# Order of the mask and score matmuls in the two PSUM bank pairs of the attention inner loop, with their accumulate flags, waits and semaphore increments

A Trainium2 kernel in raw Bass, reviewed for correctness before it was run.

## The reference

~~~python
import numpy as np
import jax
import jax.numpy as jnp
def _softmax(x, axis=-1):
    return jax.nn.softmax(x, axis=axis)
def _gelu(x):
    return jax.nn.gelu(x, approximate=True)
def _silu(x):
    return jax.nn.silu(x)
def _sigmoid(x):
    return jax.nn.sigmoid(x)
def _layernorm(x, axis=-1, eps=1e-05):
    m = jnp.mean(x, axis=axis, keepdims=True)
    v = jnp.var(x, axis=axis, keepdims=True)
    return (x - m) / jnp.sqrt(v + eps)
def _scatter_add(tgt, idx, src, axis=0):
    return tgt.at[idx].add(src)
def _segment_sum(src, seg, n):
    return jax.ops.segment_sum(src, seg, n)
kernel_name = 'mk_seq_postln_d1_jaxref_r4_88f30e'
def setup_inputs(seed: int=0):
    np.random.seed(seed)
    _w = jnp.asarray
    def _L0_attn_setup():
        import jax, jax.numpy as jnp
        import numpy as np
        import math
        DIM = 256
        NUM_HEADS = 16
        HEAD_DIM = DIM // NUM_HEADS
        MAX_BIAS = 8.0
        SCALE = HEAD_DIM ** (-0.5)
        def _alibi_slopes(n):
            def pow2(n):
                start = 2.0 ** (-2.0 ** (-(math.log2(n) - 3)))
                return [start * start ** i for i in range(n)]
            if math.log2(n).is_integer():
                return pow2(n)
            c = 2 ** math.floor(math.log2(n))
            return pow2(c) + _alibi_slopes(2 * c)[0::2][:n - c]
        def _rotate_half(t):
            t1, t2 = jnp.split(t, 2, axis=-1)
            return jnp.concatenate([-t2, t1], axis=-1)
        key = jax.random.key(seed)
        k1, k2, k3, k4 = jax.random.split(key, 4)
        B, N, C = (2, 512, DIM)
        x = jax.random.normal(k1, (B, N, C), dtype=jnp.float32)
        qkv_w = jax.random.normal(k2, (3 * C, C), dtype=jnp.float32) * C ** (-0.5)
        proj_w = jax.random.normal(k3, (C, C), dtype=jnp.float32) * C ** (-0.5)
        proj_b = jax.random.normal(k4, (C,), dtype=jnp.float32) * 0.01
        slopes = jnp.asarray(np.array(_alibi_slopes(NUM_HEADS), dtype=np.float32))
        return {'x': x, 'qkv_w': qkv_w, 'proj_w': proj_w, 'proj_b': proj_b, 'slopes': slopes}
    _L0_attn_in = _L0_attn_setup()
    def _L0_ffn_setup():
        import jax, jax.numpy as jnp
        import numpy as np
        E = 8
        K = 2
        key = jax.random.key(seed)
        ks = jax.random.split(key, 8)
        B, T, d = (4, 512, 256)
        h = 4 * d // E
        s = 0.02
        X = jax.random.normal(ks[0], (B, T, d), jnp.float32)
        routing_W = jax.random.normal(ks[1], (E, d), jnp.float32) * s
        expert_bias = jnp.zeros((E,), jnp.float32)
        sW1 = jax.random.normal(ks[2], (d, h), jnp.float32) * s
        sb1 = jnp.zeros((h,), jnp.float32)
        sW2 = jax.random.normal(ks[3], (h, d), jnp.float32) * s
        sb2 = jnp.zeros((d,), jnp.float32)
        rW1 = jax.random.normal(ks[4], (E, d, h), jnp.float32) * s
        rb1 = jnp.zeros((E, h), jnp.float32)
        rW2 = jax.random.normal(ks[5], (E, h, d), jnp.float32) * s
        rb2 = jnp.zeros((E, d), jnp.float32)
        return dict(X=X, routing_W=routing_W, expert_bias=expert_bias, sW1=sW1, sb1=sb1, sW2=sW2, sb2=sb2, rW1=rW1, rb1=rb1, rW2=rW2, rb2=rb2)
    _L0_ffn_in = _L0_ffn_setup()
    _d = {'L0_attn_x': _L0_attn_in['x'], 'L0_attn_qkv_w': _L0_attn_in['qkv_w'], 'L0_attn_proj_w': _L0_attn_in['proj_w'], 'L0_attn_proj_b': _L0_attn_in['proj_b'], 'L0_attn_slopes': _L0_attn_in['slopes'], 'L0_ffn_routing_W': _L0_ffn_in['routing_W'], 'L0_ffn_expert_bias': _L0_ffn_in['expert_bias'], 'L0_ffn_sW1': _L0_ffn_in['sW1'], 'L0_ffn_sb1': _L0_ffn_in['sb1'], 'L0_ffn_sW2': _L0_ffn_in['sW2'], 'L0_ffn_sb2': _L0_ffn_in['sb2'], 'L0_ffn_rW1': _L0_ffn_in['rW1'], 'L0_ffn_rb1': _L0_ffn_in['rb1'], 'L0_ffn_rW2': _L0_ffn_in['rW2'], 'L0_ffn_rb2': _L0_ffn_in['rb2']}
    _x0 = _d['L0_attn_x']
    _d['L0_attn_x'] = jax.random.normal(jax.random.fold_in(jax.random.key(seed), 1), (16, 512, 256), dtype=_x0.dtype)
    del _x0
    return _d
def reference(L0_attn_x, L0_attn_qkv_w, L0_attn_proj_w, L0_attn_proj_b, L0_attn_slopes, L0_ffn_routing_W, L0_ffn_expert_bias, L0_ffn_sW1, L0_ffn_sb1, L0_ffn_sW2, L0_ffn_sb2, L0_ffn_rW1, L0_ffn_rb1, L0_ffn_rW2, L0_ffn_rb2):
    def _L0_attn_ref(x, qkv_w, proj_w, proj_b, slopes):
        import jax, jax.numpy as jnp
        import numpy as np
        import math
        DIM = 256
        NUM_HEADS = 16
        HEAD_DIM = DIM // NUM_HEADS
        MAX_BIAS = 8.0
        SCALE = HEAD_DIM ** (-0.5)
        def _alibi_slopes(n):
            def pow2(n):
                start = 2.0 ** (-2.0 ** (-(math.log2(n) - 3)))
                return [start * start ** i for i in range(n)]
            if math.log2(n).is_integer():
                return pow2(n)
            c = 2 ** math.floor(math.log2(n))
            return pow2(c) + _alibi_slopes(2 * c)[0::2][:n - c]
        def _rotate_half(t):
            t1, t2 = jnp.split(t, 2, axis=-1)
            return jnp.concatenate([-t2, t1], axis=-1)
        B, N, C = x.shape
        H, D = (NUM_HEADS, HEAD_DIM)
        qkv = (x @ qkv_w.T).reshape(B, N, 3, H, D).transpose(2, 0, 3, 1, 4)
        q, k, v = (qkv[0], qkv[1], qkv[2])
        inv_freq = 1.0 / 10000.0 ** (jnp.arange(0, D, 2, dtype=jnp.float32) / D)
        freqs = jnp.arange(N, dtype=jnp.float32)[:, None] * inv_freq[None, :]
        sin = jnp.tile(jnp.sin(freqs), (1, 2))
        cos = jnp.tile(jnp.cos(freqs), (1, 2))
        q = q * cos + _rotate_half(q) * sin
        k = k * cos + _rotate_half(k) * sin
        attn = jnp.einsum('bhqd,bhkd->bhqk', q, k) * SCALE
        pos = jnp.arange(N, dtype=jnp.float32)
        diff = pos[None, :] - pos[:, None]
        diff = jnp.where(diff > 0, 0.0, diff)
        alibi = diff[None, :, :] * slopes[:, None, None] * MAX_BIAS
        attn = attn + alibi[None]
        w = jax.nn.softmax(attn, axis=-1)
        out = jnp.einsum('bhqk,bhkd->bhqd', w, v)
        out = out.transpose(0, 2, 1, 3).reshape(B, N, C)
        return out @ proj_w.T + proj_b
    def _L0_ffn_ref(X, routing_W, expert_bias, sW1, sb1, sW2, sb2, rW1, rb1, rW2, rb2):
        import jax, jax.numpy as jnp
        import numpy as np
        E = 8
        K = 2
        B, T, d = X.shape
        shared = jax.nn.silu(X @ sW1 + sb1) @ sW2 + sb2
        logits = jnp.einsum('btd,ed->bte', X, routing_W) + expert_bias
        activation = jnp.sqrt(jax.nn.softplus(logits))
        top_vals, top_idx = jax.lax.top_k(activation, K)
        combine = jnp.sum(jax.nn.one_hot(top_idx, E, dtype=X.dtype) * top_vals[..., None], axis=-2)
        Xf = X.reshape(-1, d)
        cf = combine.reshape(-1, E)
        hdn = jax.nn.silu(jnp.einsum('nd,edh->enh', Xf, rW1) + rb1[:, None, :])
        y = jnp.einsum('enh,ehd->end', hdn, rW2) + rb2[:, None, :]
        routed = jnp.einsum('ne,end->nd', cf, y).reshape(B, T, d)
        return shared + routed
    x = L0_attn_x
    x = _layernorm(x + _L0_attn_ref(x, L0_attn_qkv_w, L0_attn_proj_w, L0_attn_proj_b, L0_attn_slopes), axis=-1)
    x = _layernorm(x + _L0_ffn_ref(x, L0_ffn_routing_W, L0_ffn_expert_bias, L0_ffn_sW1, L0_ffn_sb1, L0_ffn_sW2, L0_ffn_sb2, L0_ffn_rW1, L0_ffn_rb1, L0_ffn_rW2, L0_ffn_rb2), axis=-1)
    return x
_drawn_inputs = setup_inputs
def setup_inputs(seed=0):
    import zlib
    import numpy as np
    out = dict(_drawn_inputs(seed))
    spreads = {'L0_ffn_expert_bias': (0.0, 0.1),
     'L0_ffn_sb1': (0.0, 0.732),
     'L0_ffn_sb2': (0.0, 0.1),
     'L0_ffn_rb1': (0.0, 0.501),
     'L0_ffn_rb2': (0.0, 0.1)}
    factors = {'L0_attn_proj_b': 4.119}
    for name, (base, spread) in spreads.items():
        noise = np.random.default_rng([zlib.crc32(name.encode()), seed]).standard_normal(out[name].shape)
        drawn = base * np.exp(spread * noise) if base else spread * noise
        out[name] = jnp.asarray(drawn.astype(out[name].dtype))
    for name, factor in factors.items():
        out[name] = (out[name] * factor).astype(out[name].dtype)
    return out
~~~

## The kernel before

This version passed the check below.

Parts that the change does not touch are left out, as marked.

~~~python
from contextlib import ExitStack
import numpy as np
import concourse.bass as bass
from concourse import mybir
ALU = mybir.AluOpType
ACT = mybir.ActivationFunctionType
F32 = mybir.dt.float32
BF16 = mybir.dt.bfloat16
F16 = mybir.dt.float16
F32R = mybir.dt.float32r
U32 = mybir.dt.uint32
AX = mybir.AxisListType.X
NB, T, C = 16, 512, 256
H, D = 16, 16
E = 8
NC = NB * 32
LAG = 14
APART = tuple(range(32))
PV = (1, 3)
EPS = 1e-5
NBOUND = 7
SWAP = [(i // 16) * 16 + (i % 16 + 8) % 16 for i in range(32)]
QK = ((-23, -22), (-18, -17), (-11, -7), (-5, -1))
SHUFFLE = (2, 2, 2, 5)
ROPE = (1, 1, 1, 2, 2)
PARTS_OUT = 5
V = ((11, 12), (17, 19))
XT_LOAD = -41
X_LOAD = 43
ASSEMBLE = -4
M_SPLIT, M_OUT, M_IN = (-1, -1, 2)
EVAC = 24
SUMS_OUT, SUMS_IN, RECIP, REC_OUT, REC_IN, SCALE = (1, 2, 5, 5, 6, 8)
PAIR = 9
BIASX, LAST_BIASX = 56, 48
PROJ = ((61, 61), (62, 65))
RESIDUAL = (61, 65)
VAR1 = 66
NORM1 = (68, 68)
TURN = (69, 71)
ROUTE = 72
LOGITS = 73
LOGITS_ADD = 73
TOP2 = (74, 75)
RANK = 77
PLACE = 77
TABLE = (77, 78, 79, 80, 81, 82)
SCATTER = (78, 79, 80, 81, 82, 83, 84, 84)
UP = (76, 77)
GATE = 85
DOWN = (87, 88)
BASE_OUT = 97
EXPS = 76
SOFTPLUS = (78, 99)
POW = 104
LAST_EXPS, LAST_SOFTPLUS, LAST_POW = (76, (77, 78), 79)
LOADB, TURNB, UPB, GATEB, DOWNB, STOREB = (-3, 0, 1, 2, 3, 4)
GROUPS = (6, 6, 2)
BLOCKS_AT = ((90, 4.0, 25, 252, 4.0), (92, 2.0, 27, 148, 2.0), (104, 1.25, 15, 128, 3.0))
FINALS_AT = ((278, 13, 6, 356, 13), (158, 7, 6, 214, 7), (138, 4, 2, 300, 6))
DENSE = 2
DENSE_AT = ((96, 1.75), (80, 1))
LOADD, GATED, DOWND = (-16, 1, 2)
WEIGHTS, VAR3, NORM3, OUTD = (-1, 24, 26, 27)
BASE_IN, GATHER, ADD, VAR2, NORM2, OUT = range(6)
FINAL_STEPS = ((-1, (1, 2, 2, 4), (3, 4, 5, 6), 6, 8, 9), (2, (0, 1, 3, 4), (6, 7, 8, 9), 9, 10, 11))
LATE, PREP, PADS = (14, (21, 23, 25, 27), 43)
WARM = (5, 6, 4, 4, 5)
NG = 3
NX = 4
LEAD = D - 1
FIRST, LAST = -36, NC + 200
SPARSE = NB - DENSE
ROWS = 256
REGION = ROWS + 512 * max(GROUPS)
ALL_GROUPS = GROUPS + (1,) * DENSE
GROUP_OF = [g for g, n in enumerate(ALL_GROUPS) for _ in range(n)]
LAST_OF = [sum(ALL_GROUPS[:g + 1]) - 1 for g in range(len(ALL_GROUPS))]
NBLOCKS = [4 * n + E - 1 for n in GROUPS]
FIRST_BLOCK = [sum(NBLOCKS[:g]) for g in range(len(GROUPS) + 1)]
JMAX, TMAX = max(NBLOCKS), 2 * max(GROUPS)
BLOCK_OF = {32 * LAST_OF[g] + (at + int(j * per) if j < n else at2 + int((j - n) * per2)): FIRST_BLOCK[g] + j
            for g, (at, per, n, at2, per2) in enumerate(BLOCKS_AT) for j in range(NBLOCKS[g])}
FINAL_OF = {32 * LAST_OF[g] + (at + int(k * per) if k < n else at2 + int((k - n) * per2)): LAST_OF[g] + 1 - GROUPS[g] + k
            for g, (at, per, n, at2, per2) in enumerate(FINALS_AT) for k in range(GROUPS[g])}
NGG, NGL = 3, 9
FIRST_LATE = 4 * GROUPS[0]
DENSE_OF = {32 * (SPARSE + k) + at + int(x * per): E * k + x for k, (at, per) in enumerate(DENSE_AT) for x in range(E)}
BANK = ([(("down", j), DOWN[j], DOWN[j]) for j in range(2)] + [(("qk", i), QK[i][0], QK[i][-1]) for i in range(4)]
# ... lines 90 to 93 left out
BANKB = [(("downb", 0), DOWNB), (("upb", 0), UPB), (("turnb", 0), TURNB)]
def due(s, at):
    b, r = divmod(s - at, 32)
    return b if r == 0 and 0 <= b < NB else -1
def group_due(s, at, last):
    b = due(s, at)
    if b in LAST_OF and b < SPARSE:
        return LAST_OF.index(b)
    b = due(s, last)
    return LAST_OF.index(b) if b >= SPARSE else -1
def loads(first, ahead, after):
    at = {n: s for s, n in first.items()}
    slots = {}
    for n in sorted(at):
        slots.setdefault(max([at[n] + ahead] + ([at[n - 4] + after] if n > 3 else [])), []).append(n)
    return slots
LOAD_BLOCKS, LOAD_EXPERTS = loads(BLOCK_OF, LOADB, DOWNB), loads(DENSE_OF, LOADD, DOWND)
def block_due(s, at):
    return BLOCK_OF.get(s - at, -1)
def final_due(s, step, t=0):
    for kind, steps in enumerate(FINAL_STEPS):
        at = steps[step][t] if step in (GATHER, ADD) else steps[step]
        b = FINAL_OF.get(s - at, -1)
        if b >= 0 and (b >= GROUPS[0]) == (kind == 1):
            return b
    return -1
def gathered(k):
    if k < FIRST_LATE:
        return k % NGG, k // NGG + 1
    i, n = (k - FIRST_LATE) % NGL, (k - FIRST_LATE) // NGL + 1
    return i, n + (len(range(i, FIRST_LATE, NGG)) if i < NGG else 0)
def dense_due(s, at):
    return DENSE_OF.get(s - at, -1)
def last_due(s, at):
    return next((k for k in range(DENSE) if s == 32 * (SPARSE + k) + DENSE_AT[k][0] + at), -1)
def bank_uses():
    left, uses, G = [0] * NG, [0] * NG, {}
    for s in range(FIRST, LAST):
        order = [(job, due(s, at), s + end - at) for job, at, end in BANK
                 if 0 <= due(s, at) < (SPARSE if job[0] == "rank" else NB)]
        order += [(("upd", 0), dense_due(s, 0), s)] if dense_due(s, 0) >= 0 else []
        order += [(job, block_due(s, at), s) for job, at in BANKB if block_due(s, at) >= 0]
        for job, n, end in order:
# ... lines 137 to 143 left out
def _build(nc, ctx, A, out):
    def sb(name, shape, dt=F32):
        return ctx.enter_context(nc.sbuf_tensor(name, shape, dt))
    def ps(name, shape, dt=F32):
        return ctx.enter_context(nc.psum_tensor(name, shape, dt))
    def dr(name, shape, dt):
        return nc.dram_tensor(name, shape, dt, kind="Internal").ap()
    def sem(name):
        return ctx.enter_context(nc.semaphore(name))
    qa = [sb(f"qa{i}", [128, 2, T]) for i in range(4)]
    ka = [sb(f"ka{i}", [128, 2, T]) for i in range(4)]
    ee = sb("ee", [128, 2, 7, T])
    vv = [sb(f"vv{i}", [128, LEAD + 4 * (D + 1) + 1, H]) for i in range(2)]
    xT = [sb(f"xT{i}", [128, 2, T]) for i in range(2)]
# ... lines 158 to 289 left out
    G = bank_uses()
    SETS = 6
    GROUP_OF_BLOCK = [g for g, n in enumerate(NBLOCKS) for _ in range(n)]
# ... lines 293 to 308 left out
    def query_rows(e, g, some):
        q_ = d_part[g // 4 % 2][0, 4 * (g % 4):4 * (g % 4) + 4]
        for a in some:
# ... lines 312 to 315 left out
            r0 = 64 * a + 32
            e.dma_start(qa[g % 4][r0:r0 + 16, :, :], q_[a::2, :, 1, :].rearrange("a d t -> d a t")).then_inc(qk_in[g % 4], 16)
    block = ctx.enter_context(nc.Block())
    @block.sync
    def _(e):
# ... lines 321 to 334 left out
        def parts_out(b, i):
# ... lines 336 to 340 left out
            e.dma_start(d_part[b % 2][side].rearrange("h d p t -> (h d) p t")[128 * half_:128 * half_ + 128],
                        parts_q if 4 * b + i == 1 else parts[:, :, :]).then_inc(p_w if 4 * b + i else p_k0, 16)
        def key_rows(g):
            k_ = d_part[g // 4 % 2][1, 4 * (g % 4):4 * (g % 4) + 4]
            for c in range(2):
                r0 = 64 * c
                e.dma_start(ka[g % 4][r0:r0 + 32, :, :], k_[c::2].rearrange("a d p t -> (d p) a t")).then_inc(qk_in[g % 4], 16)
                e.dma_start(ka[g % 4][r0 + 32:r0 + 48, :, :], k_[c::2, :, 0, :].rearrange("a d t -> d a t")
                            ).then_inc(qk_in[g % 4], 16)
        def assemble(g):
            if g > 3:
                e.wait_ge(s_t, 16 * (g - 3))
            if g == 1:
                e.wait_ge(s_bias2, 4)
# ... lines 355 to 418 left out
        def load_expert(n):
            x = n % E
            if n > 3:
                e.wait_ge(s_yd, n - 3)
            else:
                e.wait_ge(rb_w, 32)
                e.wait_ge(g_full[bk("v", 1, NB - 1)], full("v", 1, NB - 1))
# ... lines 426 to 445 left out
        for s in range(FIRST, LAST):
            if (g := (s - M_OUT) // 8 - 1) >= 0 and (s - M_OUT) % 8 == 0 and g < 4 * NB:
                m_out(g)
            if (g := (s - M_IN) // 8 - 1) >= 0 and (s - M_IN) % 8 == 0 and g < 4 * NB:
                m_rows_in(g)
            for g in range(4):
# ... lines 452 to 494 left out
            for i in range(4):
                if (b := due(s, QK[i][-1] + SHUFFLE[i] + PARTS_OUT)) >= 0:
                    parts_out(b, i)
                    if 4 * b + i == 1:
                        e.wait_ge(p_k0, 16)
                        key_rows(0)
            if (g := (s - ASSEMBLE) // 8) >= 0 and (s - ASSEMBLE) % 8 == 0 and g < 4 * NB:
                assemble(g)
            if (b := due(s, XT_LOAD)) > 1:
# ... lines 504 to 507 left out
                base_out(b)
            for n in LOAD_EXPERTS.get(s, ()):
                load_expert(n)
            if (k := last_due(s, OUTD)) >= 0:
                e.wait_ge(s_od, k + 1)
                e.dma_start(out[SPARSE + k].rearrange("(t p) c -> p t c", p=128), x1[(SPARSE + k) % 2][:, :, :]
                            ).then_inc(out_d, 16)
            if (b := final_due(s, BASE_IN)) >= 0:
                base_in(b)
        for i in range(2):
            e.wait_ge(out_w[i], 16 * ((SPARSE + 1 - i) // 2))
        e.wait_ge(out_d, 16 * DENSE)
    @block.tensor
    def _(e):
        def warm(n):
            for _ in range(n):
                e.matmul(pT[:, 0, 0:C], zb[:, 0:128], zb[:, 0:C], start=True, stop=True)
        def score_wait(s):
            if s == 0:
                warm(WARM[3])
                e.wait_ge(p_w, 16)
                warm(WARM[4])
            g = s // 8
            e.wait_ge(qk_in[g % 4], group_in(g))
            if s == 0:
                e.wait_ge(l_tri, 32)
                e.wait_ge(s_slope, 4)
        def score_rows(s, k):
            if s > 0:
                e.wait_ge(s_max, 2 * (s - 1) + k + 1)
            g, i, t, hh = s // 8, (s // 4) % 2, 2 * (s % 2) + k, (s // 2) % 2
            r = slice(64 * hh, 64 * hh + 62)
            e.matmul(pS[:, k, :], qa[g % 4][r, i, t * 128:t * 128 + 128].bitcast(F32R),
                     ka[g % 4][r, i, :].bitcast(F32R), start=True, stop=False)
        def score_block(s, k, a):
            i, t, hh = (s // 4) % 8, 2 * (s % 2) + k, (s // 2) % 2
            r, c0 = slice(64 * hh, 64 * hh + 64), t * 128 + 64 * a
            last = e.matmul(pS[:, k, c0:c0 + 64], tri[r, a, :], mAB[r, 1, i, :], start=False, stop=(a == 1))
            if a == 1:
                last.then_inc(s_s, 1)
        def turned_wait(d):
            g = d // 8
            e.wait_ge(m_in[g % 2], 32 * (g // 2 + 1))
        def turned_rows(d, k):
            if d > 0:
                e.wait_ge(s_exp, 2 * (d - 1) + k + 1)
            g, kt, i, hh = d // 8, 2 * (d // 4 % 2) + k, d % 2, d // 2 % 2
            r = slice(64 * hh, 64 * hh + 64)
            e.matmul(pT[:, k, :], ka[g % 4][r, i, kt * 128:kt * 128 + 128].bitcast(F32R),
                     qa[g % 4][r, i, :].bitcast(F32R), start=True, stop=False)
        def turned_block(d, k, a):
            kt, i, hh = 2 * (d // 4 % 2) + k, 2 * (d // 8 % 4) + d % 2, d // 2 % 2
            r, c0 = slice(64 * hh, 64 * hh + 64), kt * 128 + 64 * a
            last = e.matmul(pT[:, k, c0:c0 + 64], tri[r, 2 + a, :], mAB[r, 0, i, :], start=False, stop=(a == 1))
            if a == 1:
                last.then_inc(s_t, 1)
        def beside(p, s, k):
            g, i, t, hh = s // 8, (s // 4) % 2, 2 * (s % 2) + k, (s // 2) % 2
            r = slice(64 * hh, 64 * hh + 62)
            e.matmul(p[:, k, :], qa[g % 4][r, i, t * 128:t * 128 + 128].bitcast(F32R),
                     ka[g % 4][r, i, :].bitcast(F32R), start=True, stop=True)
        def weighted_values(w, k):
            g, b = w // 2, w // 8
            if k == 0:
                e.wait_ge(s_exp, 8 * w + 8)
                e.wait_ge(g_free[bk("v", w % 2, b)], full("v", w % 2, b))
                if w % 2 == 0 and g > 0:
                    e.wait_ge(s_ev, g)
            kt = 2 * (w % 2) + k
            for hh in range(4):
                h = (g % 4) * 4 + hh
                r0, m = ((LEAD + 1, D + 1), (0, 32))[g % 2]
                last = e.matmul(pV[32 * hh:32 * hh + m, :], vv[b % 2][:, 17 * kt + r0:17 * kt + r0 + m, h],
                                ee[:, k, (4 * w + 2 * (hh % 2) + hh // 2) % 7, :], start=(kt == 0), stop=(kt == 3))
            if k == 1:
                last.then_inc(s_pv, 1)
        def bank(job, i, b):
            n = G[(job, i), b][1]
            if n:
                e.wait_ge(g_free[bk(job, i, b)], n)
            return pG[bk(job, i, b)]
        def qk(b, i, c):
            half_, side = i // 2, 1 - i % 2
            col = side * 256 + half_ * 128
            if c == 0:
                if b == 0 and i > 1:
                    warm(WARM[i - 1])
                bank("qk", i, b)
                e.wait_ge(l_xT, 16 * (b + 1))
                if b == 0 and side == 0:
                    e.wait_ge(s_qscale, half_ + 1)
                if b == 0 and side == 1:
                    e.wait_ge((l_k0, l_qkv)[half_], (16, 32)[half_])
            last = e.matmul(pG[bk("qk", i, b)][:, :], wqkv[:, c, col:col + 128], xT[b % 2][:, c, :],
# ... lines 602 to 646 left out
        def rank(b):
            p = bank("rank", 0, b)
            e.wait_ge(s_both, b + 1)
            e.matmul(p[:, 0:32], before[:, 0, :], both[:, :, :].rearrange("p t e -> p (t e)"), start=True, stop=False,
                     skip_group_check=True)
            for n in (3, 2, 1):
                e.matmul(p[:, 32 - 8 * n:32], before[:, 1, :], both[:, 0:n, :].rearrange("p t e -> p (t e)"),
                         start=False, stop=(n == 1), skip_group_check=True)
            for t in range(4):
                last = e.matmul(p[:, 32:40], before[:, 1, :], both[:, t, :], start=False, stop=(t == 3),
                                skip_group_check=True)
            last.then_inc(g_full[bk("rank", 0, b)], 1)
        def up(b, c):
# ... lines 660 to 666 left out
        def down(b, j):
# ... lines 668 to 672 left out
            for k in range(2):
                t = 2 * j + k
                e.matmul(p[:, k * C:(k + 1) * C], hs[:, t * 128:t * 128 + 128], w2[:, :], start=True, stop=False)
                last = e.matmul(p[:, k * C:(k + 1) * C], on2[:, :].bitcast(F32R), sb2[:, :].bitcast(F32R),
                                start=False, stop=True)
            last.then_inc(g_full[bk("down", j, b)], 1)
        def turn_block(q):
            p = bank("turnb", 0, q)
            e.wait_ge(xg_in[q % NX], 16 * (q // NX + 1))
            for k in range(2):
                for c in range(2):
                    c0 = c * ROWS + k * 128
                    last = e.transpose(p[:, c0:c0 + 128], xg[q % NX][:, k, c * 128:c * 128 + 128], idf[:, :])
            last.then_inc(g_full[bk("turnb", 0, q)], 1)
        def up_block(q):
# ... lines 688 to 694 left out
        def down_block(q):
            p = bank("downb", 0, q)
            e.wait_ge(s_hb, q + 1)
            for k in range(2):
                e.matmul(p[:, k * C:(k + 1) * C], zbb[q % 2][:, k * 128:k * 128 + 128], wb[q % 4][:, 256:512],
                         start=True, stop=False)
                last = e.matmul(p[:, k * C:(k + 1) * C], on2[:, :].bitcast(F32R), rb2[q % 4][:, :].bitcast(F32R),
                                start=False, stop=True)
            last.then_inc(g_full[bk("downb", 0, q)], 1)
        def up_expert(n):
            b = SPARSE + n // E
            p = bank("upd", 0, n)
            e.wait_ge(wbd_in[n % 4], 32 * (n // 4 + 1))
            if n % E == 0:
                for i in range(2):
                    e.wait_ge(g_free[bk("turn", i, b)], full("turn", i, b))
            for c in range(2):
                last = e.matmul(p[:, :], wbd[n % 4][:, c * 128:c * 128 + 128], x1T[b % 2][:, c, :],
                                start=(c == 0), stop=(c == 1))
            last.then_inc(g_full[bk("upd", 0, n)], 1)
        def down_expert(n):
            e.wait_ge(s_hd, n + 1)
            if n < 2:
                e.wait_ge((s_max, s_exp)[n], 2 * NC)
            else:
                e.wait_ge(s_acc, n - 1)
            for t in range(4):
                p = (pS, pT)[n % 2][:, t // 2, (t % 2) * C:(t % 2) * C + C]
                e.matmul(p, zbd[n % 2][:, t * 128:t * 128 + 128], wbd[n % 4][:, 256:512], start=True, stop=False)
                last = e.matmul(p, on2[:, :].bitcast(F32R), rbd[n % 4].bitcast(F32R), start=False, stop=True)
            last.then_inc(s_yd, 1)
        def pair(s):
            d = s - LAG
            if 0 <= s < NC:
                score_wait(s)
            if 0 <= d < NC:
                turned_wait(d)
            apart = s % 32 in APART
            for k in range(2):
                if 0 <= s < NC:
                    score_rows(s, k)
                if 0 <= d < NC:
                    turned_rows(d, k)
                if 0 <= s < LAG:
                    beside(pT, s ^ 2, k)
                if NC <= s < NC + LAG:
                    if s == NC:
                        e.wait_ge(s_max, 2 * NC)
                    beside(pS, (d & -4) + (0, 2)[d // 2 % 2 == 0], k)
                for kk in ((k,) if apart else (0, 1) if k == 1 else ()):
                    for a in range(2):
                        if 0 <= s < NC:
                            score_block(s, kk, a)
                        if 0 <= d < NC:
                            turned_block(d, kk, a)
        e.wait_ge(s_zb0, 1)
        warm(WARM[0])
        for s in range(FIRST, LAST):
            pair(s)
            for k in range(2):
                w, r = divmod(s - LAG - PV[k], 4)
                if r == 3 and 0 <= w < NC // 4:
                    weighted_values(w, k)
            for j in range(2):
                if (b := due(s, DOWN[j])) >= 0:
                    down(b, j)
            for i in range(4):
                for c in range(2):
                    if (b := due(s, QK[i][c])) >= 0:
                        qk(b, i, c)
            for j in range(2):
                for t in range(2):
                    if (b := due(s, V[j][t])) >= 0:
                        v(b, j, t)
            for j in range(2):
                for t in range(2):
                    if (b := due(s, PROJ[j][t])) >= 0:
                        proj(b, j, t)
            for c in range(2):
                if (b := due(s, TURN[c])) >= 0:
                    turn(b, c)
            if (b := due(s, ROUTE)) >= 0:
                route(b)
            if (b := due(s, LOGITS)) >= 0:
                logits(b)
            if 0 <= (b := due(s, RANK)) < SPARSE:
                rank(b)
            for c in range(2):
                if (b := due(s, UP[c])) >= 0:
                    up(b, c)
            if (n := dense_due(s, 0)) >= 0:
                up_expert(n)
            if (n := dense_due(s, DOWND)) >= 0:
                down_expert(n)
            if (q := block_due(s, DOWNB)) >= 0:
                down_block(q)
            if (q := block_due(s, UPB)) >= 0:
                up_block(q)
            if (q := block_due(s, TURNB)) >= 0:
                turn_block(q)
    @block.vector
    def _(e):
        links = 0
        def link(ins):
            nonlocal links
            links += 1
            ins.then_inc(s_link, 1)
        def linked():
            e.wait_ge(s_link, links)
        def row_max(s):
            g, j, t = s // 8, (s // 2) % 4, 2 * (s % 2)
            if s % 32 in APART:
                for k in range(2):
                    e.wait_ge(s_s, 2 * s + k + 1)
                    e.tensor_reduce(negm[:, g % 2, j, t + k:t + k + 1], pS[:, k, :], AX, ALU.max, negate=True).then_inc(s_max, 1)
            else:
                e.wait_ge(s_s, 2 * s + 2)
                e.tensor_reduce(negm[:, g % 2, j, t:t + 2], pS[:, :, :], AX, ALU.max, negate=True).then_inc(s_max, 2)
        def m_split(g):
            i = g % 2
            e.wait_ge(s_max, 16 * g + 16)
            n_ = negm[:, i, :, :].rearrange("p (a c) t -> p c a t", c=2)
            link(e.tensor_copy(mp[:, i, :, 0, :, :].bitcast(F32R), n_))
            linked()
            link(e.tensor_tensor(mp[:, i, :, 1, :, :].bitcast(F32R), n_, mp[:, i, :, 0, :, :], ALU.subtract))
            linked()
            if g > 1:
                e.wait_ge(m_w[i], 16 * (g // 2))
            e.transpose(mT[:, i, :], mp[:, i, :, :, :, :].rearrange("p c r a t -> p (c r a t)")).then_inc(s_mT, 1)
        def reciprocals(g):
            e.wait_ge(sum_in[g % 2], 16 * (g // 2 + 1))
            if g > 1:
                e.wait_ge(rec_w[g % 2], 16 * (g // 2))
            e.reciprocal(scr[:, g % 2, :], sc[:, g % 2, :]).then_inc(s_rec, 1)
        def scale_att(g):
            e.wait_ge(rec_in[g % 2], 64 * (g // 2 + 1))
            e.tensor_tensor(pvs[:, g % SETS, :], pvs[:, g % SETS, :], rb[:, g % 2, :], ALU.mult).then_inc(s_att, 1)
        def last_pair():
            g = 4 * NB - 2
            e.wait_ge(s_att, 4 * NB)
            e.tensor_tensor(pvs[:, g % SETS, :], pvs[:, g % SETS, :], pvs[:, (g + 1) % SETS, :], ALU.add).then_inc(s_pair, 1)
        def shuffle(b, i):
            n = 4 * b + i
            e.wait_ge(g_free[bk("qk", i, b)], full("qk", i, b))
            if n == 1:
                e.stream_shuffle(sh_q, raw_q, SWAP).then_inc(s_sh, 1)
            else:
                if n:
                    e.wait_ge(s_part, n)
# ... lines 844 to 893 left out
        def top(b, n):
            if n == 1:
                linked()
            link(e.tensor_reduce(top2[:, b, n, :], R(n), AX, ALU.max))
            linked()
            link(e.tensor_tensor(R(2), R(n), over(top2[:, b, n, :]), ALU.is_equal))
            linked()
            link(e.tensor_tensor(R(3), R(2), wkey[:, :, :], ALU.mult))
            linked()
            link(e.tensor_reduce(rm[:, n, :], R(3), AX, ALU.max))
            linked()
            if n == 0 and 0 < b <= SPARSE:
                e.wait_ge(g_full[bk("rank", 0, b - 1)], full("rank", 0, b - 1))
            link(e.tensor_tensor(one[:, n, :, :], R(3), over(rm[:, n, :]), ALU.is_equal))
            linked()
            if n == 0:
                link(e.scalar_tensor_tensor(R(1), one[:, 0, :, :], -1e30, R(0), ALU.mult, ALU.add))
            else:
                e.tensor_tensor(both[:, :, :], one[:, 0, :, :], one[:, 1, :, :], ALU.add).then_inc(s_both, 1)
        def placed(b):
            p = pG[bk("rank", 0, b)]
            first = run0 if b == 0 or GROUP_OF[b] != GROUP_OF[b - 1] else run
            e.wait_ge(g_full[bk("rank", 0, b)], full("rank", 0, b))
            before_ = first[:, :].rearrange("p (a e) -> p a e", a=1).broadcast_to([128, 4, E])
# ... lines 918 to 923 left out
            linked()
            link(e.tensor_reduce(place[:, b, :, :], ones2[:, :, :, :], AX, ALU.add))
            linked()
            if b > 1:
                e.wait_ge(rows_w, 16 * 8 * (b - 1))
            e.tensor_copy(pos[:, b % 2, :, :], place[:, b, :, :]).then_inc(s_pos, 1)
        def table(g, part):
# ... lines 931 to 942 left out
            if part == 0:
# ... lines 944 to 949 left out
                linked()
                link(e.tensor_reduce(nb, cmp_, AX, ALU.add))
            if part == 1:
                linked()
# ... lines 954 to 990 left out
        def exponents(g):
            N = 8 * ALL_GROUPS[g]
# ... lines 993 to 1065 left out
        def add_expert(n):
# ... lines 1067 to 1078 left out
            for t in range(4):
                x_ = x1[b % 2][:, t, :]
                last = e.scalar_tensor_tensor(x_, (pS, pT)[n % 2][:, t // 2, (t % 2) * C:(t % 2) * C + C],
                                              comb[:, 0, k, t, x:x + 1], x_, ALU.mult, ALU.add)
            last.then_inc(s_acc, 1)
# ... lines 1084 to 1099 left out
        def P(n):
            return slp[:, n, :]
        e.wait_ge(l_sl, 16)
        link(e.tensor_scalar(P(0), sl[:, :], 32.0, None, ALU.mult))
# ... lines 1104 to 1128 left out
        linked()
        link(e.tensor_reduce(slc[:, :], hot, AX, ALU.add))
        linked()
        e.tensor_scalar(bpos[0:32, 0:7, :], bpos[0:32, 0:7, :], slc[0:32, 0:1], None, ALU.mult).then_inc(s_slp, 1)
        e.tensor_scalar(bpos[0:32, 21:28, :], bpos[0:32, 21:28, :], slc[0:32, 0:1], None, ALU.mult).then_inc(s_bias, 1)
        for s in range(FIRST, LAST):
            if 0 <= s < NC:
                row_max(s)
            if (g := (s - M_SPLIT) // 8 - 1) >= 0 and (s - M_SPLIT) % 8 == 0 and g < 4 * NB:
                m_split(g)
            if (q := block_due(s, GATEB)) >= 0:
# ... lines 1140 to 1155 left out
            for part in range(len(TABLE)):
                if (b := due(s, TABLE[part])) in LAST_OF and b < SPARSE:
                    table(GROUP_OF[b], part)
            for g in range(4):
# ... lines 1160 to 1165 left out
            for i in range(4):
                if (b := due(s, QK[i][-1] + SHUFFLE[i])) >= 0:
                    if 4 * b + i != 1:
                        shuffle(b, i)
                    if b == 0 and i in (0, 2):
                        rotate(i)
                    if b == 0 and i == 0:
                        split_queries()
                        scale_queries(1)
# ... lines 1175 to 1187 left out
                combine(k)
            if (n := dense_due(s, GATED)) >= 0:
                gate_expert(n)
            if (n := dense_due(s, DOWND)) >= 0:
                add_expert(n)
            if (k := last_due(s, VAR3)) >= 0:
                variances(k, 2)
            if s == PREP[0]:
                e.wait_ge(l_w, 272)
                e.tensor_scalar(w2[:, :], w2[:, :], 0.5, None, ALU.mult).then_inc(s_w2, 1)
            if s == PREP[1]:
                link(e.tensor_scalar(bias2[0][0:E, :], bias2[0][0:E, :], 2.0, None, ALU.mult))
                e.tensor_copy(on2[:, :].bitcast(F32R), th[:, 0:128])
            if s == PREP[2]:
                linked()
                e.tensor_copy(bias2[1].bitcast(F32R), bias2[0]).then_inc(s_rb, 1)
                e.wait_ge(s_rb, 1)
                e.tensor_tensor(bias2[2].bitcast(F32R), bias2[0], bias2[1], ALU.subtract).then_inc(s_rb, 1)
    @block.scalar
    def _(e):
        def exps(d):
            w, j = d // 4, 2 * (d % 2) + d // 2 % 2
            if d > 6:
                e.wait_ge(s_pv, (d - 7) // 4 + 1)
            if d == 0:
                e.wait_ge(b_w, 64)
            h = (d // 8 % 4) * 4 + j
            if (d + LAG) % 32 in APART:
                for k in range(2):
                    e.wait_ge(s_t, 2 * d + k + 1)
                    e.activation(ee[:, k, d % 7, :], pT[:, k, :], ACT.Exp, scale=slp[:, 6, h:h + 1]).then_inc(s_exp, 1)
            else:
                e.wait_ge(s_t, 2 * d + 2)
                e.activation(ee[:, :, d % 7, :], pT[:, :, :], ACT.Exp, scale=slp[:, 6, h:h + 1]).then_inc(s_exp, 2)
        def evacuate(g):
            e.wait_ge(s_pv, 2 * g + 2)
            if g >= SETS:
                e.wait_ge(g_full[bk("proj", 1, (g - SETS) // 4)], full("proj", 1, (g - SETS) // 4))
            e.copy(pvs[:, g % SETS, :], pV[:, :]).then_inc(s_ev, 1)
        def qk(b, i):
            e.wait_ge(g_full[bk("qk", i, b)], full("qk", i, b))
            n = 4 * b + i
            if n > 1:
                e.wait_ge(s_part, n - 1 if n == 2 else n)
            e.copy(raw_q if n == 1 else raw[:, :], pG[bk("qk", i, b)][:, :]).then_inc(g_free[bk("qk", i, b)], 1)
        def v(b, j):
            e.wait_ge(g_full[bk("v", j, b)], full("v", j, b))
            if b == 0:
                e.wait_ge(s_set, 1)
            if b > 1:
                e.wait_ge(s_pv, 8 * (b - 1))
            r0 = LEAD + 34 * j
            e.copy(vv[b % 2][:, r0:r0 + 34, :].rearrange("p (k d) h -> p k h d", k=2)[:, :, :, 1:17],
                   pG[bk("v", j, b)][:, :].rearrange("p (k h d) -> p k h d", k=2, h=H)).then_inc(g_free[bk("v", j, b)], 1)
        def turn(b, c):
            e.wait_ge(g_full[bk("turn", c, b)], full("turn", c, b))
            if b > 1:
                e.wait_ge(g_full[bk("up", 0, b - 2)], full("up", 0, b - 2))
            e.copy(x1T[b % 2][:, c, :], pG[bk("turn", c, b)][:, :]).then_inc(g_free[bk("turn", c, b)], 1)
        def route(b):
            e.wait_ge(g_full[bk("route", 0, b)], full("route", 0, b))
            e.copy(lgT[:, :], pG[bk("route", 0, b)][:, 0:128]).then_inc(g_free[bk("route", 0, b)], 1)
        def norm1(b, j):
# ... lines 1251 to 1254 left out
            for t in range(2 * j, 2 * j + 2):
                last = e.activation(x1[b % 2][:, t, :], z[:, t, :], ACT.Identity, bias=off[:, 0, t:t + 1],
                                    scale=rs[:, 0, t:t + 1])
            if j == 1:
                last.then_inc(s_x1, 1)
        def norm2(b):
            e.wait_ge(s_pow[1], b + 1)
            for t in range(4):
                last = e.activation(bs[b % 2][:, t, :], bs[b % 2][:, t, :], ACT.Identity, bias=off[:, 1, t:t + 1],
                                    scale=rs[:, 1, t:t + 1])
            last.then_inc(s_o, 1)
        def up(b):
# ... lines 1267 to 1270 left out
            e.wait_ge(g_free[bk("up", 0, b)], full("up", 0, b))
            e.activation(th[:, :], zb[:, :], ACT.Tanh, scale=0.5).then_inc(s_th, 1)
        def norm3(k):
            e.wait_ge(s_pow[2], k + 1)
            x_ = x1[(SPARSE + k) % 2]
            for t in range(4):
                last = e.activation(x_[:, t, :], x_[:, t, :], ACT.Identity, bias=off[:, 2, t:t + 1], scale=rs[:, 2, t:t + 1])
            last.then_inc(s_od, 1)
        def up_expert(n):
            e.wait_ge(g_full[bk("upd", 0, n)], full("upd", 0, n))
            if n > 1:
                e.wait_ge(s_yd, n - 1)
            else:
                e.wait_ge(g_full[bk("qk", 3, NB - 1)], full("qk", 3, NB - 1))
                e.wait_ge(g_full[bk("v", 1, NB - 1)], full("v", 1, NB - 1))
# ... lines 1286 to 1288 left out
            e.wait_ge(g_free[bk("upd", 0, n)], full("upd", 0, n))
            e.activation(thd[n % 2], zbd[n % 2], ACT.Tanh, scale=0.5).then_inc(s_thd, 1)
        def turn_block(q):
            e.wait_ge(g_full[bk("turnb", 0, q)], full("turnb", 0, q))
# ... lines 1293 to 1296 left out
        def up_block(q):
# ... lines 1298 to 1302 left out
            e.wait_ge(g_free[bk("upb", 0, q)], full("upb", 0, q))
            e.activation(thb[q % 2][:, :], zbb[q % 2][:, :], ACT.Tanh, scale=0.5).then_inc(s_thb, 1)
        def down_block(q):
            e.wait_ge(g_full[bk("downb", 0, q)], full("downb", 0, q))
# ... lines 1307 to 1319 left out
        e.dma_start(bpos[32:128], A["k_pos"][32:128]).then_inc(l_pos2, 16)
        e.dma_start(tri[:, :, :], A["k_tri"]).then_inc(l_tri, 16)
        e.dma_start(msk, A["k_msk"]).then_inc(l_tri, 16)
        for s in range(FIRST, LAST):
            if 0 <= s - LAG < NC:
                exps(s - LAG)
            if (q := block_due(s, STOREB)) >= 0:
                store_block(q)
# ... lines 1328 to 1330 left out
            for i in range(4):
                if (b := due(s, QK[i][-1])) >= 0:
                    qk(b, i)
                    if 4 * b + i == 1:
                        e.wait_ge(s_slp, 1)
                        e.wait_ge(l_pos2, 16)
                        for r in (slice(32, 64), slice(64, 128)):
                            for r0 in (0, 21):
                                e.activation(bpos[r, r0:r0 + 7, :], bpos[r, r0:r0 + 7, :], ACT.Copy, scale=slc[r, 0:1]
                                             ).then_inc(s_bias2, 1)
                    if 4 * b + i == 2:
# ... lines 1342 to 1358 left out
            if (g := group_due(s, EXPS, LAST_EXPS)) >= 0:
                e.wait_ge(s_lg, g + 1)
                e.activation(sp[:, 2, 0:8 * ALL_GROUPS[g]], sp[:, 1, 0:8 * ALL_GROUPS[g]], ACT.Exp).then_inc(s_u, 1)
            if (b := final_due(s, NORM2)) >= 0:
                norm2(b)
# ... lines 1364 to 1379 left out
    def _(e):
# ... lines 1381 to 1418 left out
        def gather(b, t):
# ... lines 1420 to 1426 left out
            elif k >= FIRST_LATE:
# ... lines 1428 to 1431 left out
                else:
                    e.wait_ge(s_t, 16 * (4 * NB - 3))
            elif k > 2:
                e.wait_ge(s_add, k - 2)
# ... lines 1436 to 1453 left out
        for half_ in range(2):
            r = slice(64 * half_, 64 * half_ + 64)
            c_ = slp[r, 2, :].rearrange("p (i c a) -> p c i a", c=2, a=1)[:, half_].broadcast_to([64, 8, 64])
            for k in range(2):
                m_ = msk[r, k, :].rearrange("p (a j) -> p a j", a=1).broadcast_to([64, 8, 64])
                e.tensor_tensor(mAB[r, k, :, :], m_, c_, ALU.mult).then_inc(s_slope, 1)
                e.wait_ge(s_slope, 2 * half_ + k + 1)
        for s in range(FIRST, LAST):
# ... lines 1462 to 1489 left out
def tables():
# ... lines 1491 to 1506 left out
    t["k_tri"] = np.tile(tri, (2, 1, 1)).astype(bf)
    t["k_msk"] = -np.tile(np.stack([below, k[None, :] <= k[:, None]], 1), (2, 1, 1)).astype(f)
# ... lines 1509 to 1513 left out
    t["k_pos"] = np.tile(pos, (16, 1, 1)).astype(f)
# ... lines 1515 to 1523 left out
def kernel(**inputs):
# ... lines 1525 to 1546 left out
    for n, v in a.items():
        v = np.ascontiguousarray(v)
        arrays["in_" + n] = v
        aps[n] = nc.dram_tensor("in_" + n, v.shape, mybir.dt.from_np(v.dtype), kind="ExternalInput").ap()
    out = nc.dram_tensor("out_0", (NB, T, C), F32, kind="ExternalOutput").ap()
# ... lines 1552 to 1555 left out
~~~

## The change

Each attention step builds two score banks and two transposed score banks from one wide float32r matmul and two narrow mask matmuls each. The change issues the mask blocks of bank 0 before its wide matmul, so a step runs as blocks(0), rows(0), rows(1), blocks(1) and the matmuls of one kind sit together. The first mask block now opens bank 0 and the wide matmul closes it, adding where a mask block wrote and overwriting elsewhere. The `APART` switch, which already held every step, goes away, and the vector and scalar engines always consume one bank at a time.

~~~diff
--- before.py
+++ after.py
@@ -14,9 +14,8 @@
 H, D = 16, 16
 E = 8
 NC = NB * 32
 LAG = 14
-APART = tuple(range(32))
 PV = (1, 3)
 EPS = 1e-5
 NBOUND = 7
 SWAP = [(i // 16) * 16 + (i % 16 + 8) % 16 for i in range(32)]
@@ -531,36 +530,44 @@
             e.wait_ge(qk_in[g % 4], group_in(g))
             if s == 0:
                 e.wait_ge(l_tri, 32)
                 e.wait_ge(s_slope, 4)
-        def score_rows(s, k):
+        def score_free(s, k):
             if s > 0:
                 e.wait_ge(s_max, 2 * (s - 1) + k + 1)
+        def score_rows(s, k):
             g, i, t, hh = s // 8, (s // 4) % 2, 2 * (s % 2) + k, (s // 2) % 2
             r = slice(64 * hh, 64 * hh + 62)
-            e.matmul(pS[:, k, :], qa[g % 4][r, i, t * 128:t * 128 + 128].bitcast(F32R),
-                     ka[g % 4][r, i, :].bitcast(F32R), start=True, stop=False)
+            last = e.matmul(pS[:, k, :], qa[g % 4][r, i, t * 128:t * 128 + 128].bitcast(F32R),
+                            ka[g % 4][r, i, :].bitcast(F32R), start=(k == 1), stop=(k == 0), skip_group_check=True)
+            if k == 0:
+                last.then_inc(s_s, 1)
         def score_block(s, k, a):
             i, t, hh = (s // 4) % 8, 2 * (s % 2) + k, (s // 2) % 2
             r, c0 = slice(64 * hh, 64 * hh + 64), t * 128 + 64 * a
-            last = e.matmul(pS[:, k, c0:c0 + 64], tri[r, a, :], mAB[r, 1, i, :], start=False, stop=(a == 1))
-            if a == 1:
+            last = e.matmul(pS[:, k, c0:c0 + 64], tri[r, a, :], mAB[r, 1, i, :], start=(k == 0 and a == 0),
+                            stop=(k == 1 and a == 1), skip_group_check=True)
+            if k == 1 and a == 1:
                 last.then_inc(s_s, 1)
         def turned_wait(d):
             g = d // 8
             e.wait_ge(m_in[g % 2], 32 * (g // 2 + 1))
-        def turned_rows(d, k):
+        def turned_free(d, k):
             if d > 0:
                 e.wait_ge(s_exp, 2 * (d - 1) + k + 1)
+        def turned_rows(d, k):
             g, kt, i, hh = d // 8, 2 * (d // 4 % 2) + k, d % 2, d // 2 % 2
             r = slice(64 * hh, 64 * hh + 64)
-            e.matmul(pT[:, k, :], ka[g % 4][r, i, kt * 128:kt * 128 + 128].bitcast(F32R),
-                     qa[g % 4][r, i, :].bitcast(F32R), start=True, stop=False)
+            last = e.matmul(pT[:, k, :], ka[g % 4][r, i, kt * 128:kt * 128 + 128].bitcast(F32R),
+                            qa[g % 4][r, i, :].bitcast(F32R), start=(k == 1), stop=(k == 0), skip_group_check=True)
+            if k == 0:
+                last.then_inc(s_t, 1)
         def turned_block(d, k, a):
             kt, i, hh = 2 * (d // 4 % 2) + k, 2 * (d // 8 % 4) + d % 2, d // 2 % 2
             r, c0 = slice(64 * hh, 64 * hh + 64), kt * 128 + 64 * a
-            last = e.matmul(pT[:, k, c0:c0 + 64], tri[r, 2 + a, :], mAB[r, 0, i, :], start=False, stop=(a == 1))
-            if a == 1:
+            last = e.matmul(pT[:, k, c0:c0 + 64], tri[r, 2 + a, :], mAB[r, 0, i, :], start=(k == 0 and a == 0),
+                            stop=(k == 1 and a == 1), skip_group_check=True)
+            if k == 1 and a == 1:
                 last.then_inc(s_t, 1)
         def beside(p, s, k):
             g, i, t, hh = s // 8, (s // 4) % 2, 2 * (s % 2) + k, (s // 2) % 2
             r = slice(64 * hh, 64 * hh + 62)
@@ -728,10 +735,21 @@
             if 0 <= s < NC:
                 score_wait(s)
             if 0 <= d < NC:
                 turned_wait(d)
-            apart = s % 32 in APART
+            def blocks(k):
+                for a in range(2):
+                    if 0 <= s < NC:
+                        score_block(s, k, a)
+                    if 0 <= d < NC:
+                        turned_block(d, k, a)
             for k in range(2):
+                if 0 <= s < NC:
+                    score_free(s, k)
+                if 0 <= d < NC:
+                    turned_free(d, k)
+                if k == 0:
+                    blocks(0)
                 if 0 <= s < NC:
                     score_rows(s, k)
                 if 0 <= d < NC:
                     turned_rows(d, k)
@@ -740,14 +758,9 @@
                 if NC <= s < NC + LAG:
                     if s == NC:
                         e.wait_ge(s_max, 2 * NC)
                     beside(pS, (d & -4) + (0, 2)[d // 2 % 2 == 0], k)
-                for kk in ((k,) if apart else (0, 1) if k == 1 else ()):
-                    for a in range(2):
-                        if 0 <= s < NC:
-                            score_block(s, kk, a)
-                        if 0 <= d < NC:
-                            turned_block(d, kk, a)
+            blocks(1)
         e.wait_ge(s_zb0, 1)
         warm(WARM[0])
         for s in range(FIRST, LAST):
             pair(s)
@@ -802,15 +815,11 @@
         def linked():
             e.wait_ge(s_link, links)
         def row_max(s):
             g, j, t = s // 8, (s // 2) % 4, 2 * (s % 2)
-            if s % 32 in APART:
-                for k in range(2):
-                    e.wait_ge(s_s, 2 * s + k + 1)
-                    e.tensor_reduce(negm[:, g % 2, j, t + k:t + k + 1], pS[:, k, :], AX, ALU.max, negate=True).then_inc(s_max, 1)
-            else:
-                e.wait_ge(s_s, 2 * s + 2)
-                e.tensor_reduce(negm[:, g % 2, j, t:t + 2], pS[:, :, :], AX, ALU.max, negate=True).then_inc(s_max, 2)
+            for k in range(2):
+                e.wait_ge(s_s, 2 * s + k + 1)
+                e.tensor_reduce(negm[:, g % 2, j, t + k:t + k + 1], pS[:, k, :], AX, ALU.max, negate=True).then_inc(s_max, 1)
         def m_split(g):
             i = g % 2
             e.wait_ge(s_max, 16 * g + 16)
             n_ = negm[:, i, :, :].rearrange("p (a c) t -> p c a t", c=2)
@@ -1211,15 +1220,11 @@
                 e.wait_ge(s_pv, (d - 7) // 4 + 1)
             if d == 0:
                 e.wait_ge(b_w, 64)
             h = (d // 8 % 4) * 4 + j
-            if (d + LAG) % 32 in APART:
-                for k in range(2):
-                    e.wait_ge(s_t, 2 * d + k + 1)
-                    e.activation(ee[:, k, d % 7, :], pT[:, k, :], ACT.Exp, scale=slp[:, 6, h:h + 1]).then_inc(s_exp, 1)
-            else:
-                e.wait_ge(s_t, 2 * d + 2)
-                e.activation(ee[:, :, d % 7, :], pT[:, :, :], ACT.Exp, scale=slp[:, 6, h:h + 1]).then_inc(s_exp, 2)
+            for k in range(2):
+                e.wait_ge(s_t, 2 * d + k + 1)
+                e.activation(ee[:, k, d % 7, :], pT[:, k, :], ACT.Exp, scale=slp[:, 6, h:h + 1]).then_inc(s_exp, 1)
         def evacuate(g):
             e.wait_ge(s_pv, 2 * g + 2)
             if g >= SETS:
                 e.wait_ge(g_full[bk("proj", 1, (g - SETS) // 4)], full("proj", 1, (g - SETS) // 4))
~~~

## The check

The check is the build for the chip, then a run in the instruction-level simulator with its race detector on. The run must end, and the outputs must be finite and agree with the reference within bounds. The ways it can end:

A. it passes
B. a data race: two accesses to the same memory (SBUF, PSUM or DRAM) that nothing orders, a PSUM bank conflict among them
C. a semaphore race: a wait that different increments can meet, or an increment or clear that is not ordered with a wait and can change what the wait sees
D. deadlock or hang: instructions wait on each other for ever, whether the build finds the cycle, the simulator stops, or the run times out
E. NaN or inf turns up in an output or on the way
F. wrong values: finite, but they differ from the reference by more than the check allows
G. a read of memory that was never written or still holds another tile's data, or an access out of bounds
H. the build refuses the kernel: no space, an operand or instruction that the hardware rules do not allow, or a check of the builder such as low-precision accumulation
I. the chip stops the program with an error

## The review, before the run

**Accumulate flags, bank 0.** This is the riskiest part. `score_block(s, 0, 0)` now has `start=True` on 64 columns, `score_block(s, 0, 1)` has `start=False` on the next 64, and `score_rows(s, 0)` has `start=False` over all 512.

The Trainium skill's PSUM page says a first matmul clears the written-bits of the whole 2 KiB bank over the quadrants it writes. It also says a later matmul adds where the bit is set and overwrites where it is clear. `pS[:, k, :]` is 512 fp32, one bank, and the block writes all 128 partitions, so all four quadrants are cleared.

Block a=1 therefore overwrites. The wide matmul adds on the 128 mask columns and overwrites the other 384, so stale scores from step s-1 do not survive.

`rank` already relies on the bank-wide clear. It starts on `p[:, 0:32]` and first touches `p[:, 32:40]` with `start=False`, in a bank that other jobs fill. Accumulating float32r with `start=False` has a precedent in `down`. One matmul that meets both set and clear bits has no precedent in the visible code.

**Bank 1.** `start=(k == 1)` on the rows and `stop=(k == 1 and a == 1)` on the last block give the old order and flags.

**Numerics.** Each column receives at most one mask block and one wide product. The sum is the same two fp32 terms in the other order, so the result is unchanged.

**Counts.** For k=0 the increment moved to `score_rows` and `turned_rows`; for k=1 it stays on block a=1. That is still two of `s_s` and two of `s_t` per step, against waits of `2 * s + k + 1` and `2 * d + k + 1`. The incrementing matmul is the last writer of its bank in both cases. `APART` was `range(32)`, so the deleted branches never ran.

**Reuse of pS and pT.** `score_free(s, 0)` and `turned_free(d, 0)` now precede `blocks(0)`, so the first write to bank 0 follows `row_max(s-1)` and `exps(d-1)` on that bank. The k=1 waits precede `score_rows(s, 1)` and `turned_rows(d, 1)`. Readers of bank 0 overlap only writes to bank 1.

**Deadlock.** Both k=0 waits preceded the k=0 increments before, and the k=0 increments still precede the k=1 waits. The dependence graph seen by the other engines has no new edge that closes a cycle.

**Start-up.** `score_wait(0)` waits for `l_tri` and `s_slope` ahead of `blocks(0)`, so `tri` and `mAB` are ready although they are now read first.

**qa and ka reuse.** `assemble(g)` waits for `s_t` at `16 * (g - 3)`, an even count, posted by `turned_block(d, 1, 1)` after every read of that group. The tail `beside` calls read groups 62 and 63 and precede the even count of their step.

**Row tiles.** With d = s-14, `d // 2 % 2` is the opposite of `s // 2 % 2`, so the score and turned streams use different row halves and different banks. Within a bank, one step stays in one row half.

**Least trust: `beside`.** In steps 0 to 13, `s_s` for k=0 now fires at `score_rows`, before `beside(pT, s ^ 2, 0)`; earlier it fired after. The step-2 `beside` on pT bank 0 uses the other row half from step 1's. Its wait, `s_max >= 3`, no longer proves that the earlier dummy ended.

Several matmuls lie between the two, including ones in the earlier dummy's own row half. The skill's TensorE page says matmuls start and end in program order. Nothing reads those dummy values, and `turned_block(0, 0, 0)` reopens the bank with `start=True`. At the tail, `beside(pS, ...)` follows `s_max >= 2 * NC`, and `down_expert` writes later on the same engine.

**Build.** `skip_group_check=True` is on every matmul of the mixed groups, as in `rank`. The `beside` and `warm` matmuls are complete groups by themselves. No name from the deleted switch remains in the visible code.

Chances: A 87%, B 4%, C 1%, D 1%, E 1%, F 3%, G 1%, H 2%, I 0%.

Forecast: A

## The result

The version failed with a data race.

~~~text
PsumBankConflict: PSUM bank conflict (core 0): PE WRITE(pT) and the earlier PE WRITE(pT) both use PSUM bank 2, partitions 0-31, and nothing orders them: the earlier instruction is PE instruction #44 and engine PE is only synchronized with PE instructions through #43. PSUM collision: two Tensor Engine matmuls from different row tiles (stationary operands at SBUF partitions 64 and 0, tiling mode 64x128) write the same PSUM bank quadrant (partitions 0-127 and 0-127) without ordering. The PE array runs different row tiles of one tiling mode concurrently; on trn2 this is NRT error 1004 (PSUM_COLLISION) at 4 or more fp32 columns per matmul and silently wrong sums at 1-2 columns. Order the two with a semaphore wait, or put them on different banks. (neuron-cc's scheduler fences such pairs, in a pass concourse does not run; Tile serializes the accesses to each PSUM bank.)
Prior Instruction I-5295 :  PE Matmult out=[dt.float32@pT_set:[[1024, 128], [1, 512]]] in=[dt.float32r@ka0_set+65536:[[1024, 62], [1, 512]], dt.float32r@qa0_set+65792:[[1024, 62], [1, 128]]] start_tensor_calc=True stop_tensor_calc=True tile_size=(64, 128) tile_position=(64, 0) 
Current Instruction I-5306 :  PE Matmult out=[dt.float32@pT_set:[[1024, 128], [1, 512]]] in=[dt.float32r@ka0_set:[[1024, 62], [1, 512]], dt.float32r@qa0_set:[[1024, 62], [1, 128]]] start_tensor_calc=True stop_tensor_calc=True tile_size=(64, 128) tile_position=(0, 0) 
~~~

## The repair

A later version passed the same check. Against the failing version:

~~~diff
--- before.py
+++ after.py
@@ -743,28 +743,28 @@
                     if 0 <= d < NC:
                         turned_block(d, k, a)
             for k in range(2):
                 if 0 <= s < NC:
                     score_free(s, k)
                 if 0 <= d < NC:
                     turned_free(d, k)
                 if k == 0:
                     blocks(0)
-                if 0 <= s < NC:
-                    score_rows(s, k)
-                if 0 <= d < NC:
-                    turned_rows(d, k)
                 if 0 <= s < LAG:
                     beside(pT, s ^ 2, k)
                 if NC <= s < NC + LAG:
                     if s == NC:
                         e.wait_ge(s_max, 2 * NC)
                     beside(pS, (d & -4) + (0, 2)[d // 2 % 2 == 0], k)
+                if 0 <= s < NC:
+                    score_rows(s, k)
+                if 0 <= d < NC:
+                    turned_rows(d, k)
             blocks(1)
         e.wait_ge(s_zb0, 1)
         warm(WARM[0])
         for s in range(FIRST, LAST):
             pair(s)
             for k in range(2):
                 w, r = divmod(s - LAG - PV[k], 4)
                 if r == 3 and 0 <= w < NC // 4:
                     weighted_values(w, k)
~~~

## Which parts matter

Each of these was run through the same check:

- only the part of the repair at lines 762 to 762 (from `blocks(1)`) of the failing version: failed with a data race ("PsumBankConflict: PSUM bank conflict (core 0): DVE READ(pS) and the earlier PE WRITE(pS) both use PSUM bank 0, partitions 0-31, and nothing orders them: the earlier instruction is PE instruction #37 and engine DVE is only synchronized with PE instructions through #35. Two engines may not access one 2048-byte PSUM bank within the same 32-partition quadrant at the same time, reads included and whether or not their bytes overlap (here partitions 0-127 on PE and 0-127 on DVE): the bank is one single-ported RAM per partition and the hardware does not arbitrat")

## Why

The fault is the order of three calls in `pair` inside the k loop: `score_rows(s, k)`, `turned_rows(d, k)`, then `beside(...)`. The change also moved the k=0 increments of `s_s` and `s_t` onto the wide matmuls. In the old order each dummy matmul of `beside` ran before the increment of its k. Now the k=0 dummy runs just after it, so no wait that the tensor engine makes before it writes bank 0 again covers that dummy.

**The pair.** The message gives the earlier matmul a stationary operand at `qa0_set+65792`, which is row 64, column 256. That makes hh=1, i=0, t=2, so the `beside` argument is 3, which is `s ^ 2` for s=1, k=0. The later one is at `qa0_set` with no offset, so the argument is 0, which is s=2, k=0. Both write all of `pT[:, 0, :]`, one from row tile 64 and one from row tile 0. Steps 0 and 1 both use row 64, so step 2 is the first change of row tile.

**The order.** At a step before LAG, `pair` issues, after `score_wait`, block, block, rows, beside, rows, beside, block, block: eight matmuls.
- In step 1, `score_rows(1, 0)` raises `s_s` to 3, and `beside(pT, 3, 0)` follows.
- `row_max(1)` needs `s_s` at 3 for k=0 and raises `s_max` to 3.
- In step 2, `score_free(2, 0)` waits for `s_max` at 3. That proves everything up to `score_rows(1, 0)`.

The message has the same numbers: the dummy is #44 and PE is synchronized through #43. The next wait, `s_max` at 4, would cover the dummy, but it comes after the second one.

**The old order.** The k=0 increment sat on `score_block(s, 0, 1)`, after the dummy. The same chain then covered it.

**The repair.** It issues `beside` after `blocks(0)` and before the wide matmuls. The k=0 increment again follows the dummy, so `s_max` at 3 now includes `beside(pT, 3, 0)`. This restores the ordering and does not merely silence the check. For k=1 the move does not change what the increment covers, because that increment is on the last matmul of `blocks(1)`.

By reading, the same gap stood in two more places, and the same move closes both. Neither was run separately.
- At s=14, `turned_block(0, 0, 0)` writes `pT` bank 0 from row 0 after step 13's dummy from row 64.
- In the tail, `beside(pS, ...)` at k=0 followed `turned_rows`, whose increment feeds the next step's `s_exp` wait.

**The run of a part.** Only the lines inserted before `blocks(1)` were applied. The earlier copies stayed, so each wide matmul was issued twice. The run failed on `pS` bank 0, with DVE synchronized through #35 and the second write at #37. Step 0's `score_rows` is #43 minus 8, which is #35, its dummy is #36, and the duplicate is #37. The insertion and the deletion are one move, and this run does not test the insertion as a repair by itself.

The accumulate flags, the `skip_group_check` arguments and the removal of `APART` are untouched by the repair, and the later version passed with them.

## On a chip

The PSUM page of the Trainium skill says that different row tiles must not access one bank at once, that software must order them, and that an overlap raises error 1004 or gives silently wrong sums. Nothing shown settles whether this pair would overlap: several matmuls lie between the two, some in the earlier one's row half, and matmuls are said to start in program order. No code shown reads the dummy values, so the harm to expect from an overlap of this pair is the 1004 status. At s=14 the later matmul is a mask block whose result `exps` reads, so wrong values are not excluded there.

## The review in hindsight

The review found the very pair and the lost order: "Its wait, `s_max >= 3`, no longer proves that the earlier dummy ended." It then closed the suspicion with "Several matmuls lie between the two" and "matmuls start and end in program order", and gave B 4%.

That step assumed that program order on one engine orders two row tiles writing one bank. The PSUM rule says software must synchronize exactly that case. Unread values and a later `start=True` do not help either, since the rule concerns the write itself.

For matmuls into one bank, the "Row tiles" paragraph checked no more than "Within a bank, one step stays in one row half", which leaves out the change of half from step 1 to step 2. The tail was closed with `s_max >= 2 * NC`, which orders the dummies against the vector engine but not against each other. Counting `score_rows(1, 0)` as the last matmul covered by `s_max` at 3, with `beside` next, gives the failure without a run.

The flags, the increment counts and the absence of deadlock were judged correctly, as far as the pass of the later version shows.

## What to carry to other kernels

When an increment moves to an earlier instruction, list every instruction that used to precede it and now follows it, and find which wait covers each one before the next access that conflicts with it. Include matmuls whose results nobody reads, because they still occupy a PSUM bank. Do not accept program order on the tensor engine between matmuls of different row tiles of one tiling mode into one bank and quadrant: ask for a semaphore chain or an explicit drain that covers the earlier one, and check it across loop trips as well as inside one.
